# A change to a kernel

A Trainium2 kernel in raw Bass. Each change is traced through the code before it is run; then its result is given, and at the end why.

## The inputs

The reference program's inputs, by name, type and shape:

~~~text
r_user_features: int32 [512, 1]
r_candidate_features: int32 [512, 1]
r_recent_features: int32 [512, 50]
L0_rec_user_emb: float32 [12500, 128]
L0_rec_cand_emb: float32 [2500, 128]
L0_rec_recent_emb: float32 [50, 2500, 128]
L0_rec_gru_W_ih: float32 [384, 128]
L0_rec_gru_W_hh: float32 [384, 128]
L0_rec_gru_b_ih: float32 [384]
L0_rec_gru_b_hh: float32 [384]
L0_rec_att_W1: float32 [512, 32]
L0_rec_att_b1: float32 [32]
L0_rec_att_a1: float32 []
L0_rec_att_W2: float32 [32, 32]
L0_rec_att_b2: float32 [32]
L0_rec_att_a2: float32 []
L0_rec_att_W3: float32 [32, 1]
L0_rec_att_b3: float32 [1]
L0_rec_aug_Wr: float32 [256, 128]
L0_rec_aug_br: float32 [128]
L0_rec_aug_Wu: float32 [256, 128]
L0_rec_aug_bu: float32 [128]
L0_rec_aug_Wh: float32 [256, 128]
L0_rec_aug_bh: float32 [128]
L0_rec_dnn_W1: float32 [384, 128]
L0_rec_dnn_b1: float32 [128]
L0_rec_bn1_g: float32 [128]
L0_rec_bn1_b: float32 [128]
L0_rec_dnn_a1: float32 []
L0_rec_dnn_W2: float32 [128, 64]
L0_rec_dnn_b2: float32 [64]
L0_rec_bn2_g: float32 [64]
L0_rec_bn2_b: float32 [64]
L0_rec_dnn_a2: float32 []
L0_rec_dnn_W3: float32 [64, 1]
L0_rec_dnn_b3: float32 [1]
~~~

## The kernel

This version passes the check below. Parts that the changes do not touch are left out, as marked.

~~~python
import concourse.bass as bass
from concourse import mybir
from contextlib import ExitStack
B = 512
P = 128
NC = B // P
T = 50
CANDS = 2500
USERS = 12500
H2 = 64
A = 32
G = P // A
LAG = 5
FIRST = LAG + 1
RING = 8
AHEAD = 4
LOOPS = (T - FIRST - AHEAD) // RING
WHOLE = T - LAG
HALVES = (slice(0, B // 2), slice(B // 2, B))
EPS = 1e-5
(IH_R, IH_Z, IH_N, HH_R, HH_Z, HH_N, AUG_R, AUG_U, AUG_H, BN1_G, BN1_B, ATT_B1, ATT_B2,
 BN2_G, BN2_B, ATT_A1, ATT_A2, DNN_A1, DNN_A2, ATT_B3, DNN_B3, SMALL) = range(22)
(W_IR, W_IZ, W_IN, W_HR, W_HZ, W_HN, W_ARX, W_AUX, W_AHX, W_ARH, W_AUH, W_AHH,
 W_DU, W_DC, W_DH, WEIGHTS) = range(16)
SPLIT = W_ARH
INPUT = W_IN + 1
def recommender(nc, recent_idx, user_idx, cand_idx, user_emb, cand_emb, recent_emb,
# ... lines 28 to 31 left out
    ALU = mybir.AluOpType
    ACT = mybir.ActivationFunctionType
    with ExitStack() as ctx:
        def sb(name, shape, dt=fp32):
            return ctx.enter_context(nc.sbuf_tensor(name, shape, dt))
        def sem(name):
            return ctx.enter_context(nc.semaphore(name))
# ... lines 39 to 41 left out
        sm = sb("sm", [P, SMALL])
        bias_r = sb("bias_r", [P, 1])
        bias_z = sb("bias_z", [P, 1])
        att_nb2 = sb("att_nb2", [P, 1])
        att_na2 = sb("att_na2", [P, 1])
# ... lines 47 to 51 left out
        d2 = sb("d2", [P, H2])
        d3 = sb("d3", [H2, 1])
# ... lines 54 to 65 left out
        fix_rows = sb("fix_rows", [P, 2, NC, P])
        x_hi = sb("x_hi", [P, 2, B], fp32r)
        x_lo = sb("x_lo", [P, 2, B], fp32r)
        user_t = sb("user_t", [P, B])
        cand_t = sb("cand_t", [P, B])
        h = sb("h", [P, RING, B])
        h_hi = sb("h_hi", [P, RING, B], fp32r)
        h_lo = sb("h_lo", [P, RING, B], fp32r)
# ... lines 74 to 81 left out
        att_c = sb("att_c", [P, B])
        att_v1 = sb("att_v1", [P, B])
        att_n1 = sb("att_n1", [P, B])
        att_o1 = sb("att_o1", [P, B])
        att_p2 = sb("att_p2", [P, B])
        att_n2 = sb("att_n2", [P, B])
        att_o2 = sb("att_o2", [P, B])
        score = sb("score", [G, B])
        score_all = sb("score_all", [P, 2, G, B])
        score_dram = nc.dram_tensor("score_dram", [G, B], fp32, kind="Internal").ap()
        ah = sb("ah", [P, 2, B])
        ar = sb("ar", [P, B])
        au = sb("au", [P, B])
        su = sb("su", [P, B])
        rh = sb("rh", [P, B])
        hhat = sb("hhat", [P, B])
        keep = sb("keep", [P, B])
        take = sb("take", [P, B])
        dy = sb("dy", [P, B])
        dn = sb("dn", [P, B])
        dz1 = sb("dz1", [P, B])
        dz2 = sb("dz2", [H2, B])
        stats = sb("stats", [P, 6])
        aggr = sb("aggr", [P, 2])
        eps = sb("eps", [P, 1])
        pace = sb("pace", [P, 1])
        table_touch = sb("table_touch", [P, 1])
        std = sb("std", [P, 1])
        rstd = sb("rstd", [P, 1])
        gain = sb("gain", [P, 1])
        offset = sb("offset", [P, 1])
        ones = sb("ones", [1, B])
        bias_rows = sb("bias_rows", [1, P + H2])
        y = sb("y", [1, B])
        def bank(name):
            return ctx.enter_context(nc.psum_tensor(name, [P, B], fp32))
        ps_r, ps_z, ps_nx, ps_nh = bank("ps_r"), bank("ps_z"), bank("ps_nx"), bank("ps_nh")
        ps_x, ps_att, ps_au = bank("ps_x"), bank("ps_att"), bank("ps_au")
        ps_a = bank("ps_a")
        fix_idx_loaded, input_w_loaded, rest_w_loaded = map(
            sem, ("fix_idx_loaded", "input_w_loaded", "rest_w_loaded"))
        idx_loaded, small_loaded, w_loaded, att_loaded, dnn_loaded = map(
            sem, ("idx_loaded", "small_loaded", "w_loaded", "att_loaded", "dnn_loaded"))
# ... lines 125 to 127 left out
        fix_gathered = [sem("user_gathered"), sem("cand_gathered")]
# ... lines 129 to 132 left out
        fix_turned, fix_copied, cand_done, att_c_ready, att_w_ready = map(
            sem, ("fix_turned", "fix_copied", "cand_done", "att_c_ready", "att_w_ready"))
        x_turned, x_hi_ready, x_lo_ready = map(sem, ("x_turned", "x_hi_ready", "x_lo_ready"))
# ... lines 136 to 138 left out
        h_ready, h_hi_ready, h_lo_ready, hc_ready = map(sem, ("h_ready", "h_hi_ready", "h_lo_ready", "hc_ready"))
        att1_done, att2_done, att3_done = map(sem, ("att1_done", "att2_done", "att3_done"))
        v1_ready, n1_ready, o1_ready, p2_ready, n2_ready, o2_ready = map(
            sem, ("v1_ready", "n1_ready", "o1_ready", "p2_ready", "n2_ready", "o2_ready"))
        score_ready, score_stored = map(sem, ("score_ready", "score_stored"))
        spread = [sem(f"spread{j}") for j in range(G)]
        ar_done, au_done, ah_done = map(sem, ("ar_done", "au_done", "ah_done"))
        ar_ready, au_ready, hhat_ready = map(sem, ("ar_ready", "au_ready", "hhat_ready"))
        rh_ready, su_ready, keep_ready, take_ready, ah_ready, constants_set, dnn_made = map(
            sem, ("rh_ready", "su_ready", "keep_ready", "take_ready", "ah_ready", "constants_set", "dnn_made"))
        dnn1_done, dnn2_done, dnn3_done, dnn_step, var_ready, std_ready, y_ready, stored = map(
            sem, ("dnn1_done", "dnn2_done", "dnn3_done", "dnn_step", "var_ready", "std_ready", "y_ready", "stored"))
        def col(c, parts=P):
            return sm[0:parts, c:c + 1]
        def exists(i, k):
            return 0 <= RING * i + k < T if isinstance(i, int) else True
        def count(eng, semaphore, value):
            if not isinstance(value, int) or value > 0:
                eng.wait_ge(semaphore, value)
        def ends_group(i, k):
            return exists(i, k) and (k % G == G - 1 or (isinstance(i, int) and RING * i + k == T - 1))
        def scores_at_once(i, k):
            return ends_group(i, k - 1) and exists(i, k) and not opening(i, k)
        def scores_later(i, k):
            return ends_group(i, k - 2) and not scores_at_once(i, k - 1)
        def group(i, k):
            return (RING // G) * i + k // G
        def opening(i, k):
            return isinstance(i, int) and RING * i + k < LAG
        def pieces(gru):
            if gru:
                return ((slice(0, B), ps_a, ps_a),)
            return (HALVES[0], ps_a, ps_nh), (HALVES[1], ps_z, ps_nx)
        def aug_count(s, piece=1):
            if isinstance(s, int) and s >= WHOLE:
                return WHOLE + 2 * (s - WHOLE) + piece + 1
            return s + 1
        def run(eng, step):
            for k in range(FIRST):
                step(0, k)
            with eng.Fori(0, LOOPS) as i:
                for k in range(FIRST, FIRST + RING):
                    step(i, k)
            for k in range(FIRST, T + LAG - RING * LOOPS):
                step(LOOPS, k)
        block = ctx.enter_context(nc.Block())
        @block.sync
        def _(sp):
            sp.dma_start(idx_raw[:, 0:T, :], recent_idx).then_inc(idx_loaded, 16)
            sp.dma_start(fix_raw[:, 0, :], user_idx).then_inc(fix_idx_loaded, 16)
            sp.dma_start(fix_raw[:, 1, :], cand_idx).then_inc(fix_idx_loaded, 16)
            sp.dma_start(w[:, 0:INPUT, :], weights[:, 0:INPUT, :]).then_inc(input_w_loaded, 16)
            sp.dma_start(w[:, INPUT:SPLIT, :], weights[:, INPUT:SPLIT, :]).then_inc(w_loaded, 16)
            sp.dma_start(sm[:], small).then_inc(small_loaded, 16)
            sp.dma_start(w[:, SPLIT:WEIGHTS, :], weights[:, SPLIT:WEIGHTS, :]).then_inc(rest_w_loaded, 16)
            sp.dma_start(w1[:], att_w1).then_inc(att_loaded, 16)
            sp.dma_start(d2[:], dnn_w2).then_inc(dnn_loaded, 16)
            sp.dma_start(d3[:], dnn_w3).then_inc(dnn_loaded, 16)
            sp.dma_start(bias_rows[:], dnn_bias).then_inc(dnn_loaded, 16)
            sp.wait_ge(diag_cleared, 2)
            for j in range(G):
                block_j = slice(A * j, A * (j + 1))
                sp.dma_start(w2_diag[block_j, block_j], att_w2).then_inc(att_loaded, 16)
                sp.dma_start(w3_diag[block_j, j:j + 1], att_w3).then_inc(att_loaded, 16)
            for g in range(-(-T // G)):
                sp.wait_ge(score_ready, g + 1)
                for j in range(G):
                    count(sp, spread[j], 16 * g)
                sp.dma_start(score_dram, score[:]).then_inc(score_stored, 16)
                sp.wait_ge(score_stored, 16 * g + 16)
                count(sp, su_ready, G * g - G)
                for j in range(min(G, T - G * g)):
                    sp.dma_start(score_all[:, g % 2, j, :], score_dram[j:j + 1, :].broadcast_to([P, B]))\
                        .then_inc(spread[j], 16)
            sp.wait_ge(y_ready, 1)
            sp.dma_start(out, y[:]).then_inc(stored, 16)
            sp.wait_ge(stored, 16)
        @block.gpsimd
        def _(pool):
# ... lines 218 to 251 left out
            def step(i, k):
                t = RING * i + k
                if (k + 1) % AHEAD == 0 and exists(i, k + 1 + AHEAD):
                    place_indices(i, k + 1 + AHEAD)
                    pool.wait_ge(idx_copied, (RING // AHEAD) * i + (k + 1) // AHEAD + 2)
                if exists(i, k + AHEAD):
                    if not opening(i, k):
                        pool.wait_ge(h_ready, t)
                        count(pool, paced, t - LAG)
                        nc.gpsimd.tensor_tensor(pace[:], identity[:, 0:1], identity[:, 0:1], ALU.mult).then_inc(paced, 1)
                    elif k == AHEAD:
                        pool.wait_ge(h_ready, 1)
                    gather(i, k + AHEAD)
                if isinstance(i, int) and t == T - AHEAD:
                    gather_fixed(0, user_emb)
            run(pool, step)
        @block.scalar
        def _(act):
            def split_x(i, k):
                act.wait_ge(x_turned, RING * i + k + 1)
                nc.scalar.activation(x_hi[:, k % 2, :], ps_x[:], ACT.Copy).then_inc(x_hi_ready, 1)
            act.wait_ge(constants_set, 1)
            nc.scalar.activation(table_touch[:], eps[:], ACT.Sigmoid).then_inc(table_loaded, 1)
            act.wait_ge(table_loaded, 1)
            split_x(0, 0)
            act.wait_ge(small_loaded, 16)
            act.wait_ge(bias_ready, 4)
            def make_score(g):
                act.wait_ge(att3_done, g + 1)
                count(act, score_stored, 16 * g)
                nc.scalar.activation(score[:], ps_att[0:G, :], ACT.Sigmoid, bias=col(ATT_B3, G))\
                    .then_inc(score_ready, 1)
            def step(i, k):
                t = RING * i + k
                s = t - LAG
                gru, aug = exists(i, k), exists(i, k - LAG)
                if isinstance(i, int) and t == T:
                    act.wait_ge(fix_turned, 2)
                    nc.scalar.activation(user_t[:], ps_x[:], ACT.Copy).then_inc(fix_copied, 1)
                if gru:
                    act.wait_ge(r_done, t + 1)
                    nc.scalar.activation(r[:], ps_r[:], ACT.Sigmoid, bias=bias_r[:]).then_inc(r_ready, 1)
                if opening(i, k) and k == G - 1:
                    act.wait_ge(fix_turned, 1)
                    nc.scalar.activation(cand_t[:], ps_att[:], ACT.Copy).then_inc(fix_copied, 1)
                if scores_later(i, k):
# ... lines 298 to 305 left out
                if gru:
                    act.wait_ge(n_pre_ready, t + 1)
                    nc.scalar.activation(n[:], n_pre[:], ACT.Tanh, bias=col(IH_N)).then_inc(n_ready, 1)
                if opening(i, k) and k < LAG - 1:
                    split_x(i, k + 2)
                if aug:
                    for p, (cols, reset, _) in enumerate(pieces(gru)):
                        act.wait_ge(ar_done, aug_count(s, p))
                        nc.scalar.activation(ar[:, cols], reset[:, cols], ACT.Sigmoid, bias=col(AUG_R)).then_inc(ar_ready, 1)
                if aug:
                    act.wait_ge(au_done, s + 1)
                    nc.scalar.activation(au[:], ps_au[:], ACT.Sigmoid, bias=col(AUG_U)).then_inc(au_ready, 1)
                if gru:
                    act.wait_ge(h_ready, t + 1)
                    nc.scalar.activation(h_hi[:, k % RING, :], h[:, k % RING, :], ACT.Copy).then_inc(h_hi_ready, 1)
                if ends_group(i, k - 1):
                    act.wait_ge(att2_done, group(i, k - 1) + 1)
                    nc.scalar.activation(att_p2[:], ps_att[:], ACT.Relu, bias=col(ATT_B2)).then_inc(p2_ready, 1)
                    nc.scalar.activation(att_n2[:], ps_att[:], ACT.Relu, bias=att_nb2[:], scale=-1.0).then_inc(n2_ready, 1)
                if aug:
                    for p, (cols, _, candidate) in enumerate(pieces(gru)):
                        act.wait_ge(ah_done, aug_count(s, p))
                        nc.scalar.activation(hhat[:, cols], candidate[:, cols], ACT.Tanh, bias=col(AUG_H))\
                            .then_inc(hhat_ready, 1)
                if scores_at_once(i, k):
                    make_score(group(i, k - 1))
            run(act, step)
            for layer, parts in ((0, P), (1, H2)):
                act.wait_ge(var_ready, layer + 1)
                nc.scalar.activation(std[0:parts], aggr[0:parts, 1:2], ACT.Sqrt, bias=eps[0:parts]).then_inc(std_ready, 1)
        @block.vector
        def _(dve):
            nc.vector.memset(eps[:], EPS).then_inc(constants_set, 1)
            nc.vector.memset(idx_all[:], 0).then_inc(idx_step, 1)
            nc.vector.memset(h[:, RING - 1, :], 0.0).then_inc(gru_zeroed, 1)
# ... lines 341 to 371 left out
            def split_x(i, k):
                dve.wait_ge(x_hi_ready, RING * i + k + 1)
                nc.vector.tensor_tensor(x_lo[:, k % 2, :], ps_x[:], x_hi[:, k % 2, :].bitcast(fp32),
                                        ALU.subtract).then_inc(x_lo_ready, 1)
# ... lines 376 to 382 left out
            for j in range(G):
                last = nc.vector.tensor_tensor(w1_c[:, j, :], w1[:, 1, :], w1[:, 2, :], ALU.subtract)
            last.then_inc(att_w_ready, 1)
            split_x(0, 0)
            def product(i, k):
                dve.wait_ge(h_ready, RING * i + k + 1)
                nc.vector.tensor_tensor(hc[:, k % G, :], h[:, k % RING, :], cand_t[:], ALU.mult).then_inc(hc_ready, 1)
            def step(i, k):
                t = RING * i + k
                s = t - LAG
                gru, aug = exists(i, k), exists(i, k - LAG)
# ... lines 394 to 406 left out
                if gru:
# ... lines 408 to 413 left out
                    nc.vector.scalar_tensor_tensor(out=zn[:], in0=z[:], scalar=1.0, in1=n[:],
                                                   op0=ALU.subtract, op1=ALU.mult).then_inc(zn_ready, 1)
                if ends_group(i, k - 1):
                    g = group(i, k - 1)
                    dve.wait_ge(att1_done, g + 1)
                    if isinstance(i, int) and g == 0:
                        dve.wait_ge(att_c_ready, 1)
                    nc.vector.tensor_tensor(att_v1[:], ps_att[:], att_c[:], ALU.add).then_inc(v1_ready, 1)
                if aug:
                    old = ah[:, (k - LAG - 1) % 2, :]
                    for p, (cols, _, _) in enumerate(pieces(gru)):
                        dve.wait_ge(ar_ready, aug_count(s, p))
                        count(dve, ah_ready, aug_count(s - 1))
                        nc.vector.tensor_tensor(rh[:, cols], ar[:, cols], old[:, cols], ALU.mult).then_inc(rh_ready, 1)
                if ends_group(i, k - 1):
                    dve.wait_ge(v1_ready, g + 1)
                    nc.vector.tensor_scalar(att_n1[:], att_v1[:], 0.0, col(ATT_A1), ALU.min, ALU.mult).then_inc(n1_ready, 1)
                    dve.wait_ge(n1_ready, g + 1)
                    nc.vector.scalar_tensor_tensor(out=att_o1[:], in0=att_v1[:], scalar=0.0, in1=att_n1[:],
                                                   op0=ALU.max, op1=ALU.add).then_inc(o1_ready, 1)
                if gru:
                    dve.wait_ge(zh_ready, t + 1)
                    dve.wait_ge(zn_ready, t + 1)
                    nc.vector.tensor_tensor(h[:, slot, :], zh[:], zn[:], ALU.subtract).then_inc(h_ready, 1)
                if opening(i, k) and k < LAG - 1:
                    split_x(i, k + 2)
                if gru:
                    dve.wait_ge(h_ready, t + 1)
                    dve.wait_ge(h_hi_ready, t + 1)
                    nc.vector.tensor_tensor(h_lo[:, slot, :], h[:, slot, :], h_hi[:, slot, :].bitcast(fp32),
                                            ALU.subtract).then_inc(h_lo_ready, 1)
                if opening(i, k) and k == G - 1:
                    product(i, 1)
                    dve.wait_ge(cand_done, 1)
                    nc.vector.tensor_scalar(att_c[:], ps_au[:], col(ATT_B1), None, ALU.add).then_inc(att_c_ready, 1)
                    product(i, 2)
                if ends_group(i, k - 1):
                    dve.wait_ge(p2_ready, g + 1)
                    dve.wait_ge(n2_ready, g + 1)
                    nc.vector.scalar_tensor_tensor(out=att_o2[:], in0=att_n2[:], scalar=att_na2[:], in1=att_p2[:],
                                                   op0=ALU.mult, op1=ALU.add).then_inc(o2_ready, 1)
                if aug:
                    new = ah[:, (k - LAG) % 2, :]
                    dve.wait_ge(spread[(k - LAG) % G], 16 * group(i, k - LAG) + 16)
                    dve.wait_ge(au_ready, s + 1)
                    nc.vector.tensor_tensor(su[:], au[:], score_all[:, ((k - LAG) // G) % 2, (k - LAG) % G, :],
                                            ALU.mult).then_inc(su_ready, 1)
                    for p, (cols, _, _) in enumerate(pieces(gru)):
                        dve.wait_ge(su_ready, s + 1)
                        nc.vector.scalar_tensor_tensor(out=keep[:, cols], in0=su[:, cols], scalar=1.0, in1=old[:, cols],
                                                       op0=ALU.subtract, op1=ALU.mult).then_inc(keep_ready, 1)
                    for p, (cols, _, _) in enumerate(pieces(gru)):
                        dve.wait_ge(hhat_ready, aug_count(s, p))
                        nc.vector.tensor_tensor(take[:, cols], su[:, cols], hhat[:, cols], ALU.mult).then_inc(take_ready, 1)
                    for p, (cols, _, _) in enumerate(pieces(gru)):
                        dve.wait_ge(keep_ready, aug_count(s, p))
                        dve.wait_ge(take_ready, aug_count(s, p))
                        nc.vector.tensor_tensor(new[:, cols], take[:, cols], keep[:, cols], ALU.subtract).then_inc(ah_ready, 1)
                if gru and not (opening(i, k) and k < G - 1):
                    if k % G == 0:
                        dve.wait_ge(att1_done, group(i, k))
                    product(i, k)
            run(dve, step)
            done = 0
            def link(ins):
                nonlocal done
                done += 1
                ins.then_inc(dnn_step, 1)
                dve.wait_ge(dnn_step, done)
            for layer, (parts, ps, ready, g_, b_, a, dst) in enumerate((
                    (P, ps_r, dnn1_done, BN1_G, BN1_B, DNN_A1, dz1),
                    (H2, ps_att, dnn2_done, BN2_G, BN2_B, DNN_A2, dz2))):
                on = slice(0, parts)
                dve.wait_ge(ready, 1)
                link(nc.vector.bn_stats(stats[on], ps[on]))
                nc.vector.bn_aggr(aggr[on], stats[on]).then_inc(var_ready, 1)
                dve.wait_ge(std_ready, layer + 1)
                link(nc.vector.reciprocal(rstd[on], std[on]))
                link(nc.vector.tensor_tensor(gain[on], rstd[on], col(g_, parts), ALU.mult))
                link(nc.vector.scalar_tensor_tensor(out=offset[on], in0=aggr[on, 0:1], scalar=gain[on],
                                                    in1=col(b_, parts), op0=ALU.mult, op1=ALU.subtract))
                for cols in HALVES:
                    link(nc.vector.tensor_scalar(dy[on, cols], ps[on, cols], gain[on], offset[on], ALU.mult, ALU.subtract))
                    link(nc.vector.tensor_scalar(dn[on, cols], dy[on, cols], 0.0, col(a, parts), ALU.min, ALU.mult))
                    nc.vector.scalar_tensor_tensor(out=dst[on, cols], in0=dy[on, cols], scalar=0.0, in1=dn[on, cols],
                                                   op0=ALU.max, op1=ALU.add).then_inc(dnn_made, 1)
            dve.wait_ge(dnn3_done, 1)
            nc.vector.tensor_scalar(y[:], ps_x[0:1, :], col(DNN_B3, 1), None, ALU.add).then_inc(y_ready, 1)
        @block.tensor
        def _(pe):
            mm = nc.tensor.matmul
            def turn(src, ps, semaphore):
                for c in range(NC):
                    last = nc.tensor.transpose(ps[:, c * P:(c + 1) * P], src[:, c, :], identity[:])
                last.then_inc(semaphore, 1)
# ... lines 509 to 511 left out
            def exact(ps, block_, hi, lo, start, stop, cols=slice(0, B)):
                mm(ps[:, cols], w_hi[:, block_, :], hi[:, cols], start=start, stop=False)
                mm(ps[:, cols], w_lo[:, block_, :], hi[:, cols], start=False, stop=False)
                return mm(ps[:, cols], w_hi[:, block_, :], lo[:, cols], start=False, stop=stop)
# ... lines 516 to 548 left out
            def attention_3(i, k):
                pe.wait_ge(o2_ready, group(i, k) + 1)
                mm(ps_att[0:G, :], w3_diag[:], att_o2[:], start=True, stop=True).then_inc(att3_done, 1)
# ... lines 552 to 575 left out
            def steady_step(i, k):
# ... lines 577 to 609 left out
                pe.wait_ge(rh_ready, s + 1)
                mm(ps_a[:], w[:, W_AHH, :], rh[:], start=False, stop=True).then_inc(ah_done, 1)
                if exists(i, k + 2):
                    pe.wait_ge(x_lo_ready, t + 2)
                    turn_x(i, k + 2)
                if scores_at_once(i, k):
                    attention_3(i, k - 1)
            def closing_step(i, k):
                t = RING * i + k
                s = t - LAG
                halves = pieces(False)
                old = ah[:, (k - LAG - 1) % 2, :]
                state_hi, state_lo = h_hi[:, (k - LAG) % RING, :], h_lo[:, (k - LAG) % RING, :]
                if t == T:
                    pe.wait_ge(fix_gathered[0], 16 * NC)
                    turn(fix_rows[:, 0], ps_x, fix_turned)
                if t == T + 1:
                    pe.wait_ge(fix_copied, 2)
                    pe.wait_ge(dnn_loaded, 48)
                    pe.wait_ge(constants_set, 2)
                    mm(ps_r[:], bias_rows[:, 0:P], ones[:], start=True, stop=False)
                    mm(ps_r[:], w[:, W_DU, :], user_t[:], start=False, stop=False)
                    mm(ps_r[:], w[:, W_DC, :], cand_t[:], start=False, stop=False)
                pe.wait_ge(au_ready, s)
                exact(ps_au, W_AUX, state_hi, state_lo, True, False)
                if scores_later(i, k):
                    attention_3(i, k - 2)
                pe.wait_ge(hhat_ready, WHOLE)
                pe.wait_ge(ar_ready, aug_count(s - 1))
                for cols, reset, _ in halves:
                    exact(reset, W_ARX, state_hi, state_lo, True, False, cols)
                if ends_group(i, k - 1):
                    attention_1(i, k - 1)
                for p, (cols, reset, _) in enumerate(halves):
                    pe.wait_ge(ah_ready, aug_count(s - 1, p))
                    mm(reset[:, cols], w[:, W_ARH, :], old[:, cols], start=False, stop=True).then_inc(ar_done, 1)
                    last = mm(ps_au[:, cols], w[:, W_AUH, :], old[:, cols], start=False, stop=p == 1)
                last.then_inc(au_done, 1)
                pe.wait_ge(hhat_ready, aug_count(s - 1))
                for cols, _, candidate in halves:
                    exact(candidate, W_AHX, state_hi, state_lo, True, False, cols)
                for p, (cols, _, candidate) in enumerate(halves):
                    pe.wait_ge(rh_ready, aug_count(s, p))
                    mm(candidate[:, cols], w[:, W_AHH, :], rh[:, cols], start=False, stop=True).then_inc(ah_done, 1)
                if ends_group(i, k - 1):
                    attention_2(i, k - 1)
            def step(i, k):
                if opening(i, k):
                    opening_step(i, k)
                elif exists(i, k):
                    steady_step(i, k)
                else:
                    closing_step(i, k)
            run(pe, step)
            pe.wait_ge(score_ready, -(-T // G))
            mm(ps_att[0:H2, :], bias_rows[:, P:P + H2], ones[:], start=True, stop=False)
            for p, cols in enumerate(HALVES):
                pe.wait_ge(ah_ready, aug_count(T - 1, p))
                last = mm(ps_r[:, cols], w[:, W_DH, :], ah[:, (T - 1) % 2, cols], start=False, stop=p == 1)
            last.then_inc(dnn1_done, 1)
            for p, cols in enumerate(HALVES):
                pe.wait_ge(dnn_made, p + 1)
                last = mm(ps_att[0:H2, cols], d2[:], dz1[:, cols], start=False, stop=p == 1)
            last.then_inc(dnn2_done, 1)
            for p, cols in enumerate(HALVES):
                pe.wait_ge(dnn_made, p + 3)
                last = mm(ps_x[0:1, cols], d3[:], dz2[:, cols], start=True, stop=True)
            last.then_inc(dnn3_done, 1)
def kernel(**inputs):
    import numpy as np
    import concourse.bacc as bacc
    from concourse.bass_utils import run_bass_kernel_spmd
    x = {name.replace("L0_rec_", ""): np.asarray(a) for name, a in inputs.items()}
    def rows_of(a, n):
        return a.reshape(n, P, a.shape[1]).transpose(1, 0, 2)
# ... lines 685 to 696 left out
    for c, a in ((IH_R, x["gru_b_ih"][0:P]), (IH_Z, x["gru_b_ih"][P:2 * P]), (IH_N, x["gru_b_ih"][2 * P:]),
# ... lines 698 to 700 left out
                 (ATT_B1, np.tile(x["att_b1"], G)), (ATT_B2, np.tile(x["att_b2"], G)),
# ... lines 702 to 724 left out
    aps = {name: nc.dram_tensor(name, a.shape, mybir.dt.from_np(a.dtype), kind="ExternalInput").ap()
           for name, a in arrays.items()}
    out = nc.dram_tensor("out", (1, B), mybir.dt.float32, kind="ExternalOutput").ap()
# ... lines 728 to 731 left out
~~~

## The check

Each version is built for the chip and then run in the instruction-level simulator with its race detector on. The run must end, and the outputs must be finite and agree with the reference within bounds. A version can fail by a data race, a semaphore race, a deadlock, NaN or inf, wrong values, a read of memory that it has not written, or a refusal by the build. The simulator fills memory that was never written with NaN and refuses most reads of bytes that still belong to an earlier tile. The race detector takes semaphore waits and drains, with what follows from them, as order. Queue order serves between TensorE's matmuls and transposes, except in the row-tile case below; on another engine it does not order a compute instruction's write after an earlier compute instruction's read, whatever the distance. It also counts as data races, when nothing orders them, two engines on one PSUM bank and 32-partition quadrant, reads included; two matmuls from different row tiles of one tiling mode into one bank and quadrant; and two Pool instructions in which different Q7 cores both read or both write the same 16 partitions, the cores being counted from each operand's start partition. A wait on an engine's compute instruction covers its earlier compute instructions. Most reads of SBUF or PSUM bytes last written under another tensor's name are refused, padding included.

## Change 1, to the kernel above

~~~diff
--- before.py
+++ after.py
@@ -97,10 +97,11 @@
         hhat = sb("hhat", [P, B])
         keep = sb("keep", [P, B])
         take = sb("take", [P, B])
-        dy = sb("dy", [P, B])
-        dn = sb("dn", [P, B])
-        dz1 = sb("dz1", [P, B])
-        dz2 = sb("dz2", [H2, B])
+        dnn_p = sb("dnn_p", [P, B])
+        dnn_n = sb("dnn_n", [P, B])
+        d2_n = sb("d2_n", [P, H2])
+        d3_n = sb("d3_n", [H2, 1])
+        dnn_na = sb("dnn_na", [P, 2])
         stats = sb("stats", [P, 6])
         aggr = sb("aggr", [P, 2])
         eps = sb("eps", [P, 1])
@@ -110,6 +111,8 @@
         rstd = sb("rstd", [P, 1])
         gain = sb("gain", [P, 1])
         offset = sb("offset", [P, 1])
+        minus = sb("minus", [P, 1])
+        shift = sb("shift", [P, 1])
         ones = sb("ones", [1, B])
         bias_rows = sb("bias_rows", [1, P + H2])
         y = sb("y", [1, B])
@@ -144,6 +147,7 @@
         spread = [sem(f"spread{j}") for j in range(G)]
         ar_done, au_done, ah_done = map(sem, ("ar_done", "au_done", "ah_done"))
         ar_ready, au_ready, hhat_ready = map(sem, ("ar_ready", "au_ready", "hhat_ready"))
+        norm_ready, d_n_ready, dnn_na_ready = map(sem, ("norm_ready", "d_n_ready", "dnn_na_ready"))
         rh_ready, su_ready, keep_ready, take_ready, ah_ready, constants_set, dnn_made = map(
             sem, ("rh_ready", "su_ready", "keep_ready", "take_ready", "ah_ready", "constants_set", "dnn_made"))
         dnn1_done, dnn2_done, dnn3_done, dnn_step, var_ready, std_ready, y_ready, stored = map(
@@ -165,22 +169,19 @@
             return (RING // G) * i + k // G
         def opening(i, k):
             return isinstance(i, int) and RING * i + k < LAG
-        def pieces(gru):
-            if gru:
-                return ((slice(0, B), ps_a, ps_a),)
-            return (HALVES[0], ps_a, ps_nh), (HALVES[1], ps_z, ps_nx)
+        reset_of, update_of, candidate_of = (ps_a, ps_z), (ps_au, ps_x), (ps_nh, ps_nx)
         def aug_count(s, piece=1):
             if isinstance(s, int) and s >= WHOLE:
                 return WHOLE + 2 * (s - WHOLE) + piece + 1
             return s + 1
-        def run(eng, step):
+        def run(eng, step, closing_step):
             for k in range(FIRST):
                 step(0, k)
             with eng.Fori(0, LOOPS) as i:
                 for k in range(FIRST, FIRST + RING):
                     step(i, k)
             for k in range(FIRST, T + LAG - RING * LOOPS):
-                step(LOOPS, k)
+                (step if exists(LOOPS, k) else closing_step)(LOOPS, k)
         block = ctx.enter_context(nc.Block())
         @block.sync
         def _(sp):
@@ -264,7 +265,7 @@
                     gather(i, k + AHEAD)
                 if isinstance(i, int) and t == T - AHEAD:
                     gather_fixed(0, user_emb)
-            run(pool, step)
+            run(pool, step, lambda i, k: None)
         @block.scalar
         def _(act):
             def split_x(i, k):
@@ -276,6 +277,10 @@
             split_x(0, 0)
             act.wait_ge(small_loaded, 16)
             act.wait_ge(bias_ready, 4)
+            def hidden_2(g):
+                act.wait_ge(att2_done, g + 1)
+                nc.scalar.activation(att_p2[:], ps_att[:], ACT.Relu, bias=col(ATT_B2)).then_inc(p2_ready, 1)
+                nc.scalar.activation(att_n2[:], ps_att[:], ACT.Relu, bias=att_nb2[:], scale=-1.0).then_inc(n2_ready, 1)
             def make_score(g):
                 act.wait_ge(att3_done, g + 1)
                 count(act, score_stored, 16 * g)
@@ -285,7 +290,7 @@
                 t = RING * i + k
                 s = t - LAG
                 gru, aug = exists(i, k), exists(i, k - LAG)
-                if isinstance(i, int) and t == T:
+                if isinstance(i, int) and t == T - 1:
                     act.wait_ge(fix_turned, 2)
                     nc.scalar.activation(user_t[:], ps_x[:], ACT.Copy).then_inc(fix_copied, 1)
                 if gru:
@@ -309,30 +314,53 @@
                 if opening(i, k) and k < LAG - 1:
                     split_x(i, k + 2)
                 if aug:
-                    for p, (cols, reset, _) in enumerate(pieces(gru)):
-                        act.wait_ge(ar_done, aug_count(s, p))
-                        nc.scalar.activation(ar[:, cols], reset[:, cols], ACT.Sigmoid, bias=col(AUG_R)).then_inc(ar_ready, 1)
-                if aug:
+                    act.wait_ge(ar_done, s + 1)
+                    nc.scalar.activation(ar[:], ps_a[:], ACT.Sigmoid, bias=col(AUG_R)).then_inc(ar_ready, 1)
                     act.wait_ge(au_done, s + 1)
                     nc.scalar.activation(au[:], ps_au[:], ACT.Sigmoid, bias=col(AUG_U)).then_inc(au_ready, 1)
                 if gru:
                     act.wait_ge(h_ready, t + 1)
                     nc.scalar.activation(h_hi[:, k % RING, :], h[:, k % RING, :], ACT.Copy).then_inc(h_hi_ready, 1)
                 if ends_group(i, k - 1):
-                    act.wait_ge(att2_done, group(i, k - 1) + 1)
-                    nc.scalar.activation(att_p2[:], ps_att[:], ACT.Relu, bias=col(ATT_B2)).then_inc(p2_ready, 1)
-                    nc.scalar.activation(att_n2[:], ps_att[:], ACT.Relu, bias=att_nb2[:], scale=-1.0).then_inc(n2_ready, 1)
+                    hidden_2(group(i, k - 1))
                 if aug:
-                    for p, (cols, _, candidate) in enumerate(pieces(gru)):
-                        act.wait_ge(ah_done, aug_count(s, p))
-                        nc.scalar.activation(hhat[:, cols], candidate[:, cols], ACT.Tanh, bias=col(AUG_H))\
-                            .then_inc(hhat_ready, 1)
+                    act.wait_ge(ah_done, s + 1)
+                    nc.scalar.activation(hhat[:], ps_a[:], ACT.Tanh, bias=col(AUG_H)).then_inc(hhat_ready, 1)
                 if scores_at_once(i, k):
                     make_score(group(i, k - 1))
-            run(act, step)
-            for layer, parts in ((0, P), (1, H2)):
+            def closing_gate(dst, bank, done, ready, s, p, bias):
+                cols = HALVES[p]
+                act.wait_ge(done, aug_count(s, p))
+                nc.scalar.activation(dst[:, cols], bank[p][:, cols], ACT.Sigmoid, bias=bias).then_inc(ready, 1)
+            def closing_candidate(s, p):
+                cols = HALVES[p]
+                act.wait_ge(ah_done, aug_count(s, p))
+                nc.scalar.activation(hhat[:, cols], candidate_of[p][:, cols], ACT.Tanh, bias=col(AUG_H))\
+                    .then_inc(hhat_ready, 1)
+            def closing_step(i, k):
+                t = RING * i + k
+                s = t - LAG
+                if t > T:
+                    closing_candidate(s - 1, 1)
+                closing_gate(ar, reset_of, ar_done, ar_ready, s, 0, col(AUG_R))
+                closing_gate(au, update_of, au_done, au_ready, s, 0, col(AUG_U))
+                if scores_later(i, k):
+                    make_score(group(i, k - 2))
+                closing_candidate(s, 0)
+                closing_gate(ar, reset_of, ar_done, ar_ready, s, 1, col(AUG_R))
+                if ends_group(i, k - 1):
+                    hidden_2(group(i, k - 1))
+                closing_gate(au, update_of, au_done, au_ready, s, 1, col(AUG_U))
+                if s == T - 1:
+                    closing_candidate(s, 1)
+            run(act, step, closing_step)
+            for layer, (parts, ps) in enumerate(((P, ps_r), (H2, ps_att))):
+                on = slice(0, parts)
                 act.wait_ge(var_ready, layer + 1)
-                nc.scalar.activation(std[0:parts], aggr[0:parts, 1:2], ACT.Sqrt, bias=eps[0:parts]).then_inc(std_ready, 1)
+                nc.scalar.activation(std[on], aggr[on, 1:2], ACT.Sqrt, bias=eps[on]).then_inc(std_ready, 1)
+                act.wait_ge(norm_ready, layer + 1)
+                nc.scalar.activation(dnn_p[on], ps[on], ACT.Relu, bias=shift[on], scale=gain[on]).then_inc(dnn_made, 1)
+                nc.scalar.activation(dnn_n[on], ps[on], ACT.Relu, bias=offset[on], scale=minus[on]).then_inc(dnn_made, 1)
         @block.vector
         def _(dve):
             nc.vector.memset(eps[:], EPS).then_inc(constants_set, 1)
@@ -387,6 +415,20 @@
             def product(i, k):
                 dve.wait_ge(h_ready, RING * i + k + 1)
                 nc.vector.tensor_tensor(hc[:, k % G, :], h[:, k % RING, :], cand_t[:], ALU.mult).then_inc(hc_ready, 1)
+            def hidden_1_sum(g):
+                dve.wait_ge(att1_done, g + 1)
+                nc.vector.tensor_tensor(att_v1[:], ps_att[:], att_c[:], ALU.add).then_inc(v1_ready, 1)
+            def hidden_1(g):
+                dve.wait_ge(v1_ready, g + 1)
+                nc.vector.tensor_scalar(att_n1[:], att_v1[:], 0.0, col(ATT_A1), ALU.min, ALU.mult).then_inc(n1_ready, 1)
+                dve.wait_ge(n1_ready, g + 1)
+                nc.vector.scalar_tensor_tensor(out=att_o1[:], in0=att_v1[:], scalar=0.0, in1=att_n1[:],
+                                               op0=ALU.max, op1=ALU.add).then_inc(o1_ready, 1)
+            def hidden_2(g):
+                dve.wait_ge(p2_ready, g + 1)
+                dve.wait_ge(n2_ready, g + 1)
+                nc.vector.scalar_tensor_tensor(out=att_o2[:], in0=att_n2[:], scalar=att_na2[:], in1=att_p2[:],
+                                               op0=ALU.mult, op1=ALU.add).then_inc(o2_ready, 1)
             def step(i, k):
                 t = RING * i + k
                 s = t - LAG
@@ -415,22 +457,16 @@
                                                    op0=ALU.subtract, op1=ALU.mult).then_inc(zn_ready, 1)
                 if ends_group(i, k - 1):
                     g = group(i, k - 1)
-                    dve.wait_ge(att1_done, g + 1)
                     if isinstance(i, int) and g == 0:
                         dve.wait_ge(att_c_ready, 1)
-                    nc.vector.tensor_tensor(att_v1[:], ps_att[:], att_c[:], ALU.add).then_inc(v1_ready, 1)
+                    hidden_1_sum(g)
                 if aug:
                     old = ah[:, (k - LAG - 1) % 2, :]
-                    for p, (cols, _, _) in enumerate(pieces(gru)):
-                        dve.wait_ge(ar_ready, aug_count(s, p))
-                        count(dve, ah_ready, aug_count(s - 1))
-                        nc.vector.tensor_tensor(rh[:, cols], ar[:, cols], old[:, cols], ALU.mult).then_inc(rh_ready, 1)
-                if ends_group(i, k - 1):
-                    dve.wait_ge(v1_ready, g + 1)
-                    nc.vector.tensor_scalar(att_n1[:], att_v1[:], 0.0, col(ATT_A1), ALU.min, ALU.mult).then_inc(n1_ready, 1)
-                    dve.wait_ge(n1_ready, g + 1)
-                    nc.vector.scalar_tensor_tensor(out=att_o1[:], in0=att_v1[:], scalar=0.0, in1=att_n1[:],
-                                                   op0=ALU.max, op1=ALU.add).then_inc(o1_ready, 1)
+                    dve.wait_ge(ar_ready, s + 1)
+                    count(dve, ah_ready, s)
+                    nc.vector.tensor_tensor(rh[:], ar[:], old, ALU.mult).then_inc(rh_ready, 1)
+                if ends_group(i, k - 1):
+                    hidden_1(g)
                 if gru:
                     dve.wait_ge(zh_ready, t + 1)
                     dve.wait_ge(zn_ready, t + 1)
@@ -448,41 +484,90 @@
                     nc.vector.tensor_scalar(att_c[:], ps_au[:], col(ATT_B1), None, ALU.add).then_inc(att_c_ready, 1)
                     product(i, 2)
                 if ends_group(i, k - 1):
-                    dve.wait_ge(p2_ready, g + 1)
-                    dve.wait_ge(n2_ready, g + 1)
-                    nc.vector.scalar_tensor_tensor(out=att_o2[:], in0=att_n2[:], scalar=att_na2[:], in1=att_p2[:],
-                                                   op0=ALU.mult, op1=ALU.add).then_inc(o2_ready, 1)
+                    hidden_2(g)
+                last = isinstance(i, int) and t == T - 1
+                if last:
+                    product(i, k)
                 if aug:
                     new = ah[:, (k - LAG) % 2, :]
                     dve.wait_ge(spread[(k - LAG) % G], 16 * group(i, k - LAG) + 16)
                     dve.wait_ge(au_ready, s + 1)
                     nc.vector.tensor_tensor(su[:], au[:], score_all[:, ((k - LAG) // G) % 2, (k - LAG) % G, :],
                                             ALU.mult).then_inc(su_ready, 1)
-                    for p, (cols, _, _) in enumerate(pieces(gru)):
-                        dve.wait_ge(su_ready, s + 1)
-                        nc.vector.scalar_tensor_tensor(out=keep[:, cols], in0=su[:, cols], scalar=1.0, in1=old[:, cols],
-                                                       op0=ALU.subtract, op1=ALU.mult).then_inc(keep_ready, 1)
-                    for p, (cols, _, _) in enumerate(pieces(gru)):
-                        dve.wait_ge(hhat_ready, aug_count(s, p))
-                        nc.vector.tensor_tensor(take[:, cols], su[:, cols], hhat[:, cols], ALU.mult).then_inc(take_ready, 1)
-                    for p, (cols, _, _) in enumerate(pieces(gru)):
-                        dve.wait_ge(keep_ready, aug_count(s, p))
-                        dve.wait_ge(take_ready, aug_count(s, p))
-                        nc.vector.tensor_tensor(new[:, cols], take[:, cols], keep[:, cols], ALU.subtract).then_inc(ah_ready, 1)
-                if gru and not (opening(i, k) and k < G - 1):
+                    dve.wait_ge(su_ready, s + 1)
+                    nc.vector.scalar_tensor_tensor(out=keep[:], in0=su[:], scalar=1.0, in1=old,
+                                                   op0=ALU.subtract, op1=ALU.mult).then_inc(keep_ready, 1)
+                    dve.wait_ge(hhat_ready, s + 1)
+                    nc.vector.tensor_tensor(take[:], su[:], hhat[:], ALU.mult).then_inc(take_ready, 1)
+                    dve.wait_ge(keep_ready, s + 1)
+                    dve.wait_ge(take_ready, s + 1)
+                    nc.vector.tensor_tensor(new, take[:], keep[:], ALU.subtract).then_inc(ah_ready, 1)
+                if not last and not (opening(i, k) and k < G - 1):
                     if k % G == 0:
                         dve.wait_ge(att1_done, group(i, k))
                     product(i, k)
-            run(dve, step)
+            def negative_weights():
+                dve.wait_ge(dnn_loaded, 48)
+                nc.vector.tensor_scalar(dnn_na[:], sm[:, DNN_A1:DNN_A2 + 1], -1.0, None, ALU.mult).then_inc(dnn_na_ready, 1)
+                dve.wait_ge(dnn_na_ready, 1)
+                nc.vector.tensor_scalar(d2_n[:], d2[:], dnn_na[:, 0:1], None, ALU.mult).then_inc(d_n_ready, 1)
+                nc.vector.tensor_scalar(d3_n[:], d3[:], dnn_na[0:H2, 1:2], None, ALU.mult).then_inc(d_n_ready, 1)
+            def closing_reset(s, p):
+                cols = HALVES[p]
+                dve.wait_ge(ar_ready, aug_count(s, p))
+                dve.wait_ge(ah_ready, aug_count(s - 1, p))
+                nc.vector.tensor_tensor(rh[:, cols], ar[:, cols], ah[:, (s - 1) % 2, cols], ALU.mult).then_inc(rh_ready, 1)
+            def closing_keep(s, p):
+                cols = HALVES[p]
+                dve.wait_ge(spread[s % G], 16 * (s // G) + 16)
+                dve.wait_ge(au_ready, aug_count(s, p))
+                nc.vector.tensor_tensor(su[:, cols], au[:, cols], score_all[:, (s // G) % 2, s % G, cols],
+                                        ALU.mult).then_inc(su_ready, 1)
+                dve.wait_ge(su_ready, aug_count(s, p))
+                nc.vector.scalar_tensor_tensor(out=keep[:, cols], in0=su[:, cols], scalar=1.0, in1=ah[:, (s - 1) % 2, cols],
+                                               op0=ALU.subtract, op1=ALU.mult).then_inc(keep_ready, 1)
+            def closing_take(s, p):
+                cols = HALVES[p]
+                dve.wait_ge(hhat_ready, aug_count(s, p))
+                nc.vector.tensor_tensor(take[:, cols], su[:, cols], hhat[:, cols], ALU.mult).then_inc(take_ready, 1)
+            def closing_state(s, p):
+                cols = HALVES[p]
+                dve.wait_ge(keep_ready, aug_count(s, p))
+                dve.wait_ge(take_ready, aug_count(s, p))
+                nc.vector.tensor_tensor(ah[:, s % 2, cols], take[:, cols], keep[:, cols], ALU.subtract).then_inc(ah_ready, 1)
+            def closing_step(i, k):
+                t = RING * i + k
+                s = t - LAG
+                if t > T:
+                    closing_take(s - 1, 1)
+                else:
+                    negative_weights()
+                if ends_group(i, k - 1):
+                    hidden_1_sum(group(i, k - 1))
+                closing_reset(s, 0)
+                if t > T:
+                    closing_state(s - 1, 1)
+                if ends_group(i, k - 1):
+                    hidden_1(group(i, k - 1))
+                closing_keep(s, 0)
+                closing_take(s, 0)
+                closing_reset(s, 1)
+                closing_state(s, 0)
+                if ends_group(i, k - 1):
+                    hidden_2(group(i, k - 1))
+                closing_keep(s, 1)
+                if s == T - 1:
+                    closing_take(s, 1)
+                    closing_state(s, 1)
+            run(dve, step, closing_step)
             done = 0
             def link(ins):
                 nonlocal done
                 done += 1
                 ins.then_inc(dnn_step, 1)
                 dve.wait_ge(dnn_step, done)
-            for layer, (parts, ps, ready, g_, b_, a, dst) in enumerate((
-                    (P, ps_r, dnn1_done, BN1_G, BN1_B, DNN_A1, dz1),
-                    (H2, ps_att, dnn2_done, BN2_G, BN2_B, DNN_A2, dz2))):
+            for layer, (parts, ps, ready, g_, b_) in enumerate((
+                    (P, ps_r, dnn1_done, BN1_G, BN1_B), (H2, ps_att, dnn2_done, BN2_G, BN2_B))):
                 on = slice(0, parts)
                 dve.wait_ge(ready, 1)
                 link(nc.vector.bn_stats(stats[on], ps[on]))
@@ -490,13 +575,10 @@
                 dve.wait_ge(std_ready, layer + 1)
                 link(nc.vector.reciprocal(rstd[on], std[on]))
                 link(nc.vector.tensor_tensor(gain[on], rstd[on], col(g_, parts), ALU.mult))
+                nc.vector.tensor_scalar(minus[on], gain[on], -1.0, None, ALU.mult)
                 link(nc.vector.scalar_tensor_tensor(out=offset[on], in0=aggr[on, 0:1], scalar=gain[on],
                                                     in1=col(b_, parts), op0=ALU.mult, op1=ALU.subtract))
-                for cols in HALVES:
-                    link(nc.vector.tensor_scalar(dy[on, cols], ps[on, cols], gain[on], offset[on], ALU.mult, ALU.subtract))
-                    link(nc.vector.tensor_scalar(dn[on, cols], dy[on, cols], 0.0, col(a, parts), ALU.min, ALU.mult))
-                    nc.vector.scalar_tensor_tensor(out=dst[on, cols], in0=dy[on, cols], scalar=0.0, in1=dn[on, cols],
-                                                   op0=ALU.max, op1=ALU.add).then_inc(dnn_made, 1)
+                nc.vector.tensor_scalar(shift[on], offset[on], -1.0, None, ALU.mult).then_inc(norm_ready, 1)
             dve.wait_ge(dnn3_done, 1)
             nc.vector.tensor_scalar(y[:], ps_x[0:1, :], col(DNN_B3, 1), None, ALU.add).then_inc(y_ready, 1)
         @block.tensor
@@ -614,67 +696,75 @@
                     turn_x(i, k + 2)
                 if scores_at_once(i, k):
                     attention_3(i, k - 1)
+                if isinstance(i, int) and t == T - 2:
+                    pe.wait_ge(fix_gathered[0], 16 * NC)
+                    pe.wait_ge(x_lo_ready, T)
+                    turn(fix_rows[:, 0], ps_x, fix_turned)
+            def closing_inputs(s, p):
+                cols = HALVES[p]
+                state_hi, state_lo = h_hi[:, s % RING, :], h_lo[:, s % RING, :]
+                pe.wait_ge(au_ready, aug_count(s - 1, p))
+                exact(update_of[p], W_AUX, state_hi, state_lo, True, False, cols)
+                pe.wait_ge(ar_ready, aug_count(s - 1, p))
+                exact(reset_of[p], W_ARX, state_hi, state_lo, True, False, cols)
+                pe.wait_ge(hhat_ready, aug_count(s - 1, p))
+                exact(candidate_of[p], W_AHX, state_hi, state_lo, True, False, cols)
+            def closing_gates(s, p):
+                cols = HALVES[p]
+                old = ah[:, (s - 1) % 2, cols]
+                pe.wait_ge(ah_ready, aug_count(s - 1, p))
+                mm(reset_of[p][:, cols], w[:, W_ARH, :], old, start=False, stop=True).then_inc(ar_done, 1)
+                mm(update_of[p][:, cols], w[:, W_AUH, :], old, start=False, stop=True).then_inc(au_done, 1)
+            def closing_candidate(s, p):
+                cols = HALVES[p]
+                pe.wait_ge(rh_ready, aug_count(s, p))
+                mm(candidate_of[p][:, cols], w[:, W_AHH, :], rh[:, cols], start=False, stop=True).then_inc(ah_done, 1)
             def closing_step(i, k):
                 t = RING * i + k
                 s = t - LAG
-                halves = pieces(False)
-                old = ah[:, (k - LAG - 1) % 2, :]
-                state_hi, state_lo = h_hi[:, (k - LAG) % RING, :], h_lo[:, (k - LAG) % RING, :]
                 if t == T:
-                    pe.wait_ge(fix_gathered[0], 16 * NC)
-                    turn(fix_rows[:, 0], ps_x, fix_turned)
-                if t == T + 1:
                     pe.wait_ge(fix_copied, 2)
-                    pe.wait_ge(dnn_loaded, 48)
-                    pe.wait_ge(constants_set, 2)
-                    mm(ps_r[:], bias_rows[:, 0:P], ones[:], start=True, stop=False)
-                    mm(ps_r[:], w[:, W_DU, :], user_t[:], start=False, stop=False)
-                    mm(ps_r[:], w[:, W_DC, :], cand_t[:], start=False, stop=False)
-                pe.wait_ge(au_ready, s)
-                exact(ps_au, W_AUX, state_hi, state_lo, True, False)
-                if scores_later(i, k):
-                    attention_3(i, k - 2)
-                pe.wait_ge(hhat_ready, WHOLE)
-                pe.wait_ge(ar_ready, aug_count(s - 1))
-                for cols, reset, _ in halves:
-                    exact(reset, W_ARX, state_hi, state_lo, True, False, cols)
-                if ends_group(i, k - 1):
+                    pe.wait_ge(h_ready, T)
+                    pe.wait_ge(h_lo_ready, T)
+                    closing_inputs(s, 0)
                     attention_1(i, k - 1)
-                for p, (cols, reset, _) in enumerate(halves):
-                    pe.wait_ge(ah_ready, aug_count(s - 1, p))
-                    mm(reset[:, cols], w[:, W_ARH, :], old[:, cols], start=False, stop=True).then_inc(ar_done, 1)
-                    last = mm(ps_au[:, cols], w[:, W_AUH, :], old[:, cols], start=False, stop=p == 1)
-                last.then_inc(au_done, 1)
-                pe.wait_ge(hhat_ready, aug_count(s - 1))
-                for cols, _, candidate in halves:
-                    exact(candidate, W_AHX, state_hi, state_lo, True, False, cols)
-                for p, (cols, _, candidate) in enumerate(halves):
-                    pe.wait_ge(rh_ready, aug_count(s, p))
-                    mm(candidate[:, cols], w[:, W_AHH, :], rh[:, cols], start=False, stop=True).then_inc(ah_done, 1)
+                closing_gates(s, 0)
+                closing_inputs(s, 1)
+                closing_candidate(s, 0)
                 if ends_group(i, k - 1):
                     attention_2(i, k - 1)
+                closing_gates(s, 1)
+                if s + 1 < T:
+                    closing_inputs(s + 1, 0)
+                closing_candidate(s, 1)
+                if ends_group(i, k - 1):
+                    attention_3(i, k - 1)
             def step(i, k):
                 if opening(i, k):
                     opening_step(i, k)
-                elif exists(i, k):
+                else:
                     steady_step(i, k)
-                else:
-                    closing_step(i, k)
-            run(pe, step)
-            pe.wait_ge(score_ready, -(-T // G))
-            mm(ps_att[0:H2, :], bias_rows[:, P:P + H2], ones[:], start=True, stop=False)
+            run(pe, step, closing_step)
+            pe.wait_ge(dnn_loaded, 48)
+            pe.wait_ge(constants_set, 2)
+            mm(ps_r[:], w[:, W_DC, :], cand_t[:], start=True, stop=False)
+            mm(ps_r[:], w[:, W_DU, :], user_t[:], start=False, stop=False)
+            mm(ps_r[:], bias_rows[:, 0:P], ones[:], start=False, stop=False)
             for p, cols in enumerate(HALVES):
                 pe.wait_ge(ah_ready, aug_count(T - 1, p))
                 last = mm(ps_r[:, cols], w[:, W_DH, :], ah[:, (T - 1) % 2, cols], start=False, stop=p == 1)
             last.then_inc(dnn1_done, 1)
-            for p, cols in enumerate(HALVES):
-                pe.wait_ge(dnn_made, p + 1)
-                last = mm(ps_att[0:H2, cols], d2[:], dz1[:, cols], start=False, stop=p == 1)
-            last.then_inc(dnn2_done, 1)
-            for p, cols in enumerate(HALVES):
-                pe.wait_ge(dnn_made, p + 3)
-                last = mm(ps_x[0:1, cols], d3[:], dz2[:, cols], start=True, stop=True)
-            last.then_inc(dnn3_done, 1)
+            pe.wait_ge(score_ready, -(-T // G))
+            mm(ps_att[0:H2, :], bias_rows[:, P:P + H2], ones[:], start=True, stop=False)
+            pe.wait_ge(d_n_ready, 2)
+            pe.wait_ge(dnn_made, 1)
+            mm(ps_att[0:H2, :], d2[:], dnn_p[:], start=False, stop=False)
+            pe.wait_ge(dnn_made, 2)
+            mm(ps_att[0:H2, :], d2_n[:], dnn_n[:], start=False, stop=True).then_inc(dnn2_done, 1)
+            pe.wait_ge(dnn_made, 3)
+            mm(ps_x[0:1, :], d3[:], dnn_p[0:H2, :], start=True, stop=False)
+            pe.wait_ge(dnn_made, 4)
+            mm(ps_x[0:1, :], d3_n[:], dnn_n[0:H2, :], start=False, stop=True).then_inc(dnn3_done, 1)
 def kernel(**inputs):
     import numpy as np
     import concourse.bacc as bacc
~~~

### Trace

1. Hunks, in order.
 - Buffers: `dy, dn, dz1, dz2` go; `dnn_p, dnn_n, d2_n, d3_n, dnn_na, minus, shift` arrive.
 - Semaphores: `norm_ready, d_n_ready, dnn_na_ready` are added.
 - `pieces` gives way to `reset_of=(ps_a, ps_z)`, `update_of=(ps_au, ps_x)`, `candidate_of=(ps_nh, ps_nx)`; `run` takes a `closing_step`.
 - Pool passes an empty closing step.
 - ACT: `user_t` copied at t == T-1; whole-width steady gates; half-width closing step; the last layers use two Relu passes.
 - DVE: helpers, `product` moved earlier for t == T-1, new closing step, `negative_weights`, `minus`/`shift`.
 - PE: the user turn moves to t == T-2; closing work is split into `closing_inputs`, `closing_gates`, `closing_candidate`; the final matmuls are reordered.

2. Loop numbers. `LOOPS` = (50-6-4)//8 = 5. The Fori covers t = 6..45, and the tail has k = 6..14 at i = 5, so t = 46..54. Steady steps end at t = 49 with s = 44; closing steps are t = 50..54 with s = 45..49. `aug_count(44, p)` = 45, `aug_count(45, 0)` = 46, `aug_count(45, 1)` = 47, `aug_count(49, 1)` = 55. Doubling the increments of `au_done`, `au_ready` and `su_ready` in closing fits these counts: one per half, five steps, 45 + 10 = 55. The sync wait `count(sp, su_ready, G * g - G)` reaches at most 44 at g = 12, still in the single-increment range.

3. Does the moved user turn hit `ps_x` while it is read? At t = 48 PE waits `x_lo_ready, T` = 50. That counter is raised once per x, and the DVE subtract that raises it first waits on `x_hi_ready`, so both readers of x for step 49 are done. No turn for step 50 exists. ACT copies at t = 49 after `fix_turned` 2. PE waits `fix_copied, 2` before any closing write, and `ps_x` as `update_of[1]` is first written after that. Closed by `pe.wait_ge(fix_copied, 2)`.

4. PE entry into closing, t = 50, s = 45. The printed sequence is: `fix_copied` 2, `h_ready` 50, `h_lo_ready` 50, then `closing_inputs(45, 0)`:
 `pe.wait_ge(au_ready, aug_count(s - 1, p))` (45), exact into `ps_au`;
 `pe.wait_ge(ar_ready, aug_count(s - 1, p))` (45), exact into `reset_of[0]` = `ps_a`, columns 0..255, start=True;
 only then `pe.wait_ge(hhat_ready, aug_count(s - 1, p))` (45), exact into `ps_nh`.
 Question: who last uses `ps_a` before that write? In the steady step PE writes the candidate there: `mm(ps_a[:], w[:, W_AHH, :], rh[:], start=False, stop=True).then_inc(ah_done, 1)`. ACT reads it at t = 49: `act.wait_ge(ah_done, s + 1)` and `nc.scalar.activation(hhat[:], ps_a[:], ACT.Tanh, ...).then_inc(hhat_ready, 1)`, raising `hhat_ready` to 45. So `ps_a` in steady mode serves both reset and candidate, and the wait that frees it is `hhat_ready` 45, not `ar_ready` 45.

5. Can an earlier wait cover that read indirectly? ACT order within step 49 is: `user_t` copy (`fix_copied` 2), r, the other gru work, ar (`ar_ready` 45), au (`au_ready` 45), `h_hi` (`h_hi_ready` 50), then hhat. Everything PE waits on from ACT lies before hhat. `h_ready` 50 comes from DVE's h subtract, which precedes `take`. `h_lo_ready` 50 depends on `h_hi_ready` 50, again before hhat. DVE's `hhat_ready` wait for `take` comes after `h_lo` in its step, so `h_lo_ready` does not carry it either.

6. Could PE wait elsewhere between the `ah_done` matmul of t = 49 and the closing write? The printed tail of `steady_step` gives: `exists(i, k + 2)` is t = 51, false; `scores_at_once(5, 9)` needs `ends_group(5, 8)`, where 8 % 4 = 0 and t = 48 is not 49, so false; `t == T - 2` is false. Nothing follows. Left-out lines of `steady_step` precede the `rh_ready` wait and so cannot order a read that starts after `ah_done` 45. The removed code had `pe.wait_ge(hhat_ready, WHOLE)` before the reset exacts, with WHOLE = 45, exactly this edge.
 Consequently ACT's Tanh read of `ps_a` and PE's start=True write of `ps_a` are unordered, on the same bank, quadrants and columns. The Trainium skill's PSUM page says the hardware neither arbitrates nor stalls for two engines on one bank and quadrant at once.

7. Does the same hole recur for s >= 46? Closing candidates live in `ps_nh`/`ps_nx`, resets in `ps_a`/`ps_z`. The waits on `ar_ready` and `hhat_ready` then match their own banks, so it is only the changeover. For half 1 at s = 45, `ps_z` and `ps_nx` were last read in gru step 49, which `h_ready` 50 covers. `ps_nh` likewise.

8. Is there a deadlock in closing? PE at t = 50: inputs(45,0), attention_1, gates(45,0), inputs(45,1), candidate(45,0), attention_2, gates(45,1), inputs(46,0), candidate(45,1), attention_3. ACT: ar0, au0, hhat0, ar1, `hidden_2`, au1. DVE: `negative_weights`, sum, reset0, `hidden_1`, keep0, take0, reset1, state0, `hidden_2`, keep1. Inputs(46,0) needs au 46, ar 46 and hhat 46, each from half 0 of s = 45, whose chain ends in candidate(45,0), earlier on PE. ACT's half-1 Tanh comes at t = 51's start, after candidate(45,1). Score 12: `scores_later(5, 11)` is true, so ACT makes it at t = 51, before DVE needs `spread[0]` at 208 for s = 48. No cycle.

9. Final layers. `minus` has no increment, but `norm_ready` rises on a later DVE instruction, which covers it. `shift` = -offset, so p = relu(y) and n = relu(-y), and the weights -a*d2, -a*d3 give PReLU; columns 17 and 18 are adjacent in `sm`. Rewriting `dnn_p` in layer 1 follows `var_ready` 2, which follows `dnn2_done`. `ps_x[0:1]` is rewritten after `dnn_made` 3, past ACT's last `ps_x` read. These hold.

10. Weighing. The single fault is at t = 50, on every schedule: no chain of semaphores orders ACT's hhat(44) read of `ps_a` before PE's reset exact into `ps_a`. Overwritten values would also follow, but the race is met first. The forecast is a data race between TensorE and ScalarE on `ps_a`.

Verdict before the run: it fails with a data race (chance of passing: 4 in 100).

### Result

The version failed with a data race.

~~~text
PsumBankConflict: PSUM bank conflict (core 0): PE WRITE(ps_a) and the earlier Activation READ(ps_a) both use PSUM bank 7, partitions 0-31, and nothing orders them: the earlier instruction is Activation instruction #424 and engine PE is only synchronized with Activation instructions through #423.
Prior Instruction I-916 : ACT Activation wait:S[ah_done]>=45 out=[dt.float32@hhat_set:[[512, 128], [1, 512]]] in=[dt.float32@ps_a_set:[[512, 128], [1, 512]], dt.float32@sm_set+8:[[21, 128], [1, 1]], 1, 0] func=ActivationFunctionType.Tanh  update:S[hhat_ready]++1
Current Instruction I-2752 :  PE Matmult wait:S[ar_ready]>=45 out=[dt.float32@ps_a_set:[[512, 128], [1, 256]]] in=[dt.float32r@h_hi_set+2560:[[4096, 128], [1, 256]], dt.float32r@w_hi_set+768:[[1152, 128], [1, 128]]] start_tensor_calc=True stop_tensor_calc=False tile_size=(128, 128) tile_position=(0, 0) 
~~~

## Trying a fix

Steps 4 to 6 found this. Activation #424, waiting on `ah_done` 45, is the Tanh read of `ps_a` (bank 7). The matmul after `ar_ready` 45 overwrites it, while PE is ordered only through #423. Entry into closing needs the dropped `hhat_ready` 45 wait.

~~~diff
--- before.py
+++ after.py
@@ -727,4 +727,5 @@
                     pe.wait_ge(h_ready, T)
                     pe.wait_ge(h_lo_ready, T)
+                    pe.wait_ge(hhat_ready, WHOLE)
                     closing_inputs(s, 0)
                     attention_1(i, k - 1)
~~~

`hhat_ready` reaches 45 only after the Tanh read of `ps_a`, so the closing write is ordered behind it. That read needs only `ah_done` 45, which PE issued earlier, so no cycle arises. From s = 46 reset and candidate have separate banks, freed by their own waits. The remaining risk is a fault hidden in later closing steps or final layers; the counts recounted there, 47 to 55, agree, though left-out lines leave some doubt. Chance of passing: 88 in 100.

The patched version passed the check.

The run confirms the missing edge; the patched version was not run on a chip. The patch cures the fault, but also holds the `ps_au` matmuls, giving up their overlap with the Tanh; the wait could stand after them in `closing_inputs`, a form that was not run. "needs only `ah_done` 45" is false: ACT's queue first passes `act.wait_ge(h_ready, t + 1)`, among other waits; the passed run shows that no cycle arises all the same. "47 to 55" is also wrong: `aug_count(45, 0)` gives 46.

## Why change 1 failed

Two engines on one PSUM bank and quadrant need an order between them; the check's rules and the Trainium skill's PSUM page both rest on this. The page adds that colliding reads mostly get wrong data, so results on a chip could be wrong if the two overlap (not run). Before the change, `pe.wait_ge(hhat_ready, WHOLE)` stood ahead of the closing reset matmuls and supplied that order.

The trace in hindsight. The forecast was right, and for the real cause. Steps 4 to 6 decided it.

Step 10 overreaches. It says "Overwritten values would also follow"; the missing order makes that possible, not certain, and no run shows it.

Step 7's claims about the last reads of `ps_z`, `ps_nx` and `ps_nh` rest partly on left-out lines. The patched version leaves that code unchanged and is clean, which settles for the checker the deadlock question of step 8 and the final layers of step 9; for those reads it speaks only for the patched version, since the added `hhat_ready` wait can order them too.

To carry over. When a change moves or regroups matmuls at the point where a PSUM bank switches roles, find each other engine's last access to the bank under the old role and check that waits or drains, directly or through a chain, order it before the first write under the new one, not merely before a later write in the same helper.
